# A change to a kernel

A Trainium2 kernel in raw Bass. Each change is traced through the code before it is run; then its result is given, and at the end why.

## The inputs

The reference program's inputs, by name, type and shape:

~~~text
L0_attn_u: float32 [4, 1024, 128]
L0_attn_nu_log: float32 [64]
L0_attn_theta_log: float32 [64]
L0_attn_gamma_log: float32 [64]
L0_attn_B_re: float32 [64, 128]
L0_attn_B_im: float32 [64, 128]
L0_attn_C_re: float32 [128, 64]
L0_attn_C_im: float32 [128, 64]
L0_attn_D: float32 [128, 128]
L0_ffn_ln1_w: float32 [128]
L0_ffn_ln2_w: float32 [128]
L0_ffn_wq: float32 [128, 128]
L0_ffn_wk: float32 [128, 128]
L0_ffn_wv: float32 [128, 128]
L0_ffn_wo: float32 [128, 128]
L0_ffn_gate_w: float32 [8, 128]
L0_ffn_w1: float32 [8, 256, 128]
L0_ffn_w2: float32 [8, 128, 256]
L0_ffn_w3: float32 [8, 256, 128]
~~~

## The kernel

This version passes the check below. Parts that the changes do not touch are left out, as marked.

~~~python
from contextlib import ExitStack
import numpy as np
import concourse.bass as bass
from concourse import mybir
F32 = mybir.dt.float32
BF16 = mybir.dt.bfloat16
F32R = mybir.dt.float32r
I32 = mybir.dt.int32
U32 = mybir.dt.uint32
ALU = mybir.AluOpType
ACT = mybir.ActivationFunctionType
AX_X = mybir.AxisListType.X
P = 128
B, L, H = 4, 1024, 128
NS = 64
NH, HD = 16, 8
NE, INTER = 8, 256
TILES = L // P
HQ = 4
NQ = NH // HQ
QUADS = B * NQ
HALF = 512
PARTS = 2
CROSS = PARTS * PARTS * HD
ROWS = CROSS + PARTS
ODD = 64
VW = 32
BLOCKS = B * L // HALF
EARLY = BLOCKS - 2
CAP_A, CAP_B = EARLY * HALF, 2 * HALF
TILES_A, TILES_B = 56, 24
# ... lines 32 to 37 stand in the diff
EPS = 1e-5
ROUND = 1.5 * 2.0 ** 23
TWO_PI = (6.28125, 0.0019350051879882812, 3.0199159819567e-07)
def rsqrt_seed(eng, step, v, y, t):
    step(eng.tensor_scalar(t.bitcast(I32), v.bitcast(I32), 1, None, ALU.logical_shift_right))
    step(eng.tensor_scalar(y.bitcast(I32), t.bitcast(I32), -1.0, float(0x5F3759DF), ALU.mult, ALU.add))
def rsqrt_newton(eng, step, v, y, t):
    step(eng.scalar_tensor_tensor(t, y, -0.5, y, ALU.mult, ALU.mult))
    step(eng.tensor_tensor(t, t, v, ALU.mult))
    step(eng.scalar_tensor_tensor(y, t, 1.5, y, ALU.add, ALU.mult))
def rsqrt_steps(eng, step, v, y, t):
    rsqrt_seed(eng, step, v, y, t)
    for _ in range(3):
        rsqrt_newton(eng, step, v, y, t)
def build_program(nc, x, nu2, theta2, gamma_row, b_pack, b_swap, c_re_t, c_im_t, d_t, ln1, ln2,
                  wq_t, wk_t, wv_t, wo_t, gate_t, w1_t, w3_t, w2_t, out):
    nc.disable_value_cache = True
    ctx = ExitStack()
    with ctx:
        def sb(name, shape, dt=F32):
            return ctx.enter_context(nc.sbuf_tensor(name, shape, dt))
        def sem(name):
            return ctx.enter_context(nc.semaphore(name))
        q_parts = nc.dram_tensor("q_parts", [QUADS * CROSS, HQ * L], F32).ap()
        k_parts = nc.dram_tensor("k_parts", [QUADS * CROSS, HQ * L], F32).ap()
        by_token = nc.dram_tensor("by_token", [SPARE + ROWS_A + ROWS_B, H], F32).ap()
        ps = ctx.enter_context(nc.psum_tensor("ps", [P, 8, 512], F32))
        by_expert_rows = nc.dram_tensor("by_expert_rows", [ROWS_A + ROWS_B, RW], F32).ap()
        ws = sb("ws", [P, 4, L])
        wk4 = sb("wk4", [P, 4, L])
        vall = sb("vall", [P, QUADS, TILES, HQ * HD])
        w13 = sb("w13", [P, 2, NE, INTER])
        xacc = sb("xacc", [P, B * TILES, H])
        zres = sb("zres", [P, B * TILES, H])
        att = sb("att", [P, QUADS, TILES, HQ * HD])
        wB = sb("wB", [P, 2, P])
        wC = sb("wC", [P, 2, H])
        wD = sb("wD", [P, H])
        wq = sb("wq", [P, H])
        wk = sb("wk", [P, H])
        wv = sb("wv", [P, H])
        wo = sb("wo", [P, H])
        wgate = sb("wgate", [P, NE])
        w2 = sb("w2", [P, NE, IC, H])
# ... lines 82 to 84 left out
        ident = sb("ident", [P, P])
# ... lines 86 to 93 left out
        bu_back, state_back, x_cos, x_sin = (wk4[:, i, :] for i in range(4))
# ... lines 95 to 100 left out
        prob = sb("prob", [P, 8, HALF])
        qpack = sb("qpack", [P, 2, 2, HQ // 2, HALF], F32R)
        kpack = sb("kpack", [P, 2, HQ // 2, L], F32R)
        vpad = sb("vpad", [P, 2, TILES, HQ, VW])
        smax = sb("smax", [P, 2, 2, HQ // 2, 4, 2])
        nmax = sb("nmax", [P, 2, HQ // 2, 4])
        mpart = sb("mpart", [P, 2, PARTS, HQ // 2, 4])
        mtr = sb("mtr", [HQ * 4 * PARTS, P])
        oT = sb("oT", [P, HALF])
        rden = sb("rden", [P, 4 * HQ])
# ... lines 111 to 117 left out
        run = sb("run", [P, 5, NE])
        ranks = sb("ranks", [P, 2, 4, NE])
        logit = sb("logit", [P, 4, NE])
        pick = sb("pick", [P, 2, 4, NE])
        work = sb("work", [P, 2, 4, NE])
        hot = sb("hot", [P, 4, NE])
        gap = sb("gap", [P, 4])
        weigh = sb("weigh", [P, 2, 4])
        power = sb("power", [P, 4])
        tanh = sb("tanh", [P, 4])
        slot_f = sb("slot_f", [P, 2, 4])
        slots = sb("slots", [P, 2, 4], I32)
        token = sb("token", [P, 4])
        share = sb("share", [P, 2, B * TILES])
        counts = sb("counts", [P, 3, NE])
        front = qk2[:, :, :, :].rearrange("p w a l -> p (w a l)").bitcast(F32)
        a_stage, a_T3, a_out, h_sq = (front[:, i * HALF:(i + 1) * HALF] for i in range(4))
        h_rows = front[:, 4 * HALF:4 * HALF + 4 * RW].rearrange("p (k c) -> p k c", k=4)
# ... lines 136 to 149 stand in the diff
        skipped = h_sq[:, 0:TILES_A * NE].rearrange("p (n e) -> p n e", e=NE)
        place_f = front[:, 7 * HALF:7 * HALF + 4 * TILES_A].rearrange("p (k n) -> p k n", k=4)
        row_of = front[:, 7 * HALF + 4 * TILES_A:7 * HALF + 4 * TILES_A + TILES_T]
        table = front[:, 8 * HALF - 2 * TILES_T:8 * HALF].bitcast(I32).rearrange("p (k n) -> p k n", k=2)
        x_T = ws[:, 0, :].rearrange("p (g n) -> p g n", g=2)
        flat13 = w13[:, :, :, :].rearrange("p j e c -> p (j e c)")
        gact, hid, hid_T = (prob[:, 2 * i:2 * i + 2, :].rearrange("p a (b n) -> p (a b) n", b=2) for i in range(3))
        x_in, angle_in, w_in, wl_in = sem("x_in"), sem("angle_in"), sem("w_in"), sem("wl_in")
        consts = sem("consts")
        dve_self = sem("dve_self")
        act_self = sem("act_self")
        lam_ready, sin_ready = sem("lam_ready"), sem("sin_ready")
        trig_red = sem("trig_red")
        bu_read, centred = sem("bu_read"), sem("centred")
        b_scaled = sem("b_scaled")
        u_turned, bu_done, y_done, a_turned, qk_done, v_done = (
            sem(n) for n in ("u_turned", "bu_done", "y_done", "a_turned", "qk_done", "v_done"))
        uT_saved, aT_saved = sem("uT_saved"), sem("aT_saved")
        u_ready, z_ready, z_kept, a_ready = sem("u_ready"), sem("z_ready"), sem("z_kept"), sem("a_ready")
        hi_ready = sem("hi_ready")
        lo_ready = sem("lo_ready")
        v_saved = sem("v_saved")
        parts_out = sem("parts_out")
        pack_in = [sem("pack_in0"), sem("pack_in1")]
        pads = sem("pads")
        passed = sem("passed")
        q_clear = sem("q_clear")
        vpad_in = sem("vpad_in")
        row_full, row_free = sem("row_full"), sem("row_free")
        col_full, col_free = sem("col_full"), sem("col_free")
        pv_done = sem("pv_done")
        m_split, m_placed = sem("m_split"), sem("m_placed")
        o_saved = sem("o_saved")
        zeros, zero_out = sem("zeros"), sem("zero_out")
        gp_self = sem("gp_self")
        att_st, h_read = sem("att_st"), sem("h_read")
        f_norm, f_gap, f_hot, f_tanh = (
# ... lines 187 to 193 stand in the diff
        x_turned, x_saved = sem("x_turned"), sem("x_saved")
        up_done, gate_done, hid_done, ht_done, ht_saved, down_done, y_saved = (
            sem(n) for n in ("up_done", "gate_done", "hid_done", "ht_done", "ht_saved", "down_done", "y_saved"))
        fr_full, fr_free = sem("fr_full"), sem("fr_free")
        added, late_added = sem("added"), sem("late_added")
        stored = sem("stored")
        def bank(i, n=1):
            return ps[:, i:i + n, :].rearrange("p a n -> p (a n)")
        def loop(eng, first, end):
            return nc.Fori(first, end, engines=bass.OrderedEngineSet([eng.engine]), hint_back_edge=True)
        block = ctx.enter_context(nc.Block())
        UNITS = 2 * TILES * HQ
        JOB = UNITS // 2
        PAIRS = UNITS // 2
        RING = 8
        START = 3
        TURN = 5
# ... lines 211 to 215 left out
        PV_BANK = 7
# ... lines 217 to 233 left out
        def col_pos(v, kind):
            return 1 + v + sum(len(names) for g, names in EXTRA[kind].items() if g < v // HQ)
        def item_pos(name, kind):
            g = next(g for g, names in EXTRA[kind].items() if name in names)
            return col_pos(4 * g + 3, kind) + 1 + EXTRA[kind][g].index(name)
        def col_base(i, kind):
            if kind == "plain":
                return i * TWO_PLAIN
            return (i - 2) * TWO_FRONT + (2 * TWO_PLAIN + (0 if kind == "even" else ITEMS["even"]))
        LAST_BASE = col_base(QUADS // 2 - 1, "end")
        ALL_COLS = LAST_BASE + col_pos(UNITS - 1, "end") + 1
        LAST_ROWS = (QUADS - 1) * ROW_ITEMS
        O_LAST = LAST_ROWS + pair_pos(PAIRS - 1) + 1
        FINAL_BANK = 5
        def row_banks(pos):
            return 2 * (pos % 2)
        def col_bank(pos, kind):
            return 4 + (pos + PHASE[kind]) % 3
        X_BANK, FRONT_BANK, UP_BANK, HT_BANK, Y_BANK = 0, 1, 2, 4, 6
        GROUPS_A, GROUPS = TILES_A // 4, TILES_T // 4
# ... lines 254 to 260 stand in the diff
            for b in range(B):
                sp.dma_start(xacc[:, b * TILES:(b + 1) * TILES, :],
                             x[b].rearrange("(t p) h -> p t h", p=P)).then_inc(x_in, 16)
            for dst, src in ((w13[:, 0], w1_t), (w13[:, 1], w3_t), (w2[:, :], w2_t)):
                sp.dma_start(dst, src).then_inc(wl_in, 16)
            def save_parts(b):
                for part, (ready, first) in enumerate(((hi_ready, 1), (lo_ready, 3))):
                    for w, dram in enumerate((q_parts, k_parts)):
                        sp.wait_ge(ready, b * 2 + (w + first))
                        for j in range(NQ):
                            rows = dram[bass.ds(b * (NQ * CROSS) + j * CROSS, CROSS), :]
                            if w == 0:
                                both = rows.rearrange("(g o d) (h l) -> g (d h) o l", g=PARTS, o=PARTS, h=HQ)
                            else:
                                both = rows.rearrange("(o g d) (h l) -> g (d h) o l", g=PARTS, o=PARTS, h=HQ)
                            sp.dma_start(both[part],
                                         qk2[32 * j:32 * j + 32, w, part, :].bitcast(F32).unsqueeze(1)
                                         .to_broadcast([32, PARTS, L])).then_inc(parts_out, 16)
            def load_k(n, slot):
                for par in range(2):
                    r = par * ODD
                    sp.dma_start(
                        kpack[r:r + CROSS, slot, :, :].bitcast(F32),
                        k_parts[bass.ds(n * CROSS, CROSS), :]
                        .rearrange("r (a b l) -> r a b l", b=2, l=L)[:, :, par, :]).then_inc(pack_in[slot], 16)
            def load_q(n, slot, half):
                for par in range(2):
                    r = par * ODD
                    sp.dma_start(
                        qpack[r:r + CROSS, slot, half, :, :].bitcast(F32),
                        q_parts[bass.ds(n * CROSS, CROSS), :]
                        .rearrange("r (a b l) -> r a b l", b=2, l=L)[:, :, par, half * HALF:(half + 1) * HALF]
                    ).then_inc(pack_in[slot], 16)
            def place_maxima(slot, half):
                for par in range(2):
                    r = par * ODD + CROSS
                    sp.dma_start(
# ... lines 298 to 300 left out
            with sp.Fori(0, B - 1) as b:
                save_parts(b)
            sp.wait_ge(parts_out, (B - 1) * BATCH_PARTS)
# ... lines 304 to 308 left out
            sp.wait_ge(col_free, 1)
            place_maxima(0, 0)
            sp.wait_ge(parts_out, B * BATCH_PARTS)
            def sp_quad(n, slot, base, kind):
                sp.wait_ge(col_free, base + (item_pos("m_own", kind) + 1))
                place_maxima(slot, 1)
                sp.wait_ge(col_full, base + (col_pos(JOB - 1, kind) + 1))
                load_q(n, slot, 0)
                sp.wait_ge(col_free, base + (item_pos("m_next", kind) + 1))
                place_maxima(1 - slot, 0)
                sp.wait_ge(col_full, base + (col_pos(UNITS - 1, kind) + 1))
                load_k(n, slot)
                load_q(n, slot, 1)
            with sp.Fori(0, 2) as i:
                for slot in range(2):
                    sp_quad(2 * i + (2 + slot), slot, col_base(i, "plain") + slot * COL_ITEMS, "plain")
            with sp.Fori(0, EARLY - 1) as t:
                sp_quad(2 * t + 6, 0, col_base(t + 2, "even"), "even")
                sp_quad(2 * t + 7, 1, col_base(t + 2, "odd"), "odd")
            base = col_base(QUADS // 2 - 1, "even")
            sp.wait_ge(col_free, base + (item_pos("m_own", "even") + 1))
            place_maxima(0, 1)
            sp.wait_ge(col_free, base + (item_pos("m_next", "even") + 1))
            place_maxima(1, 0)
            sp.wait_ge(col_free, LAST_BASE + (item_pos("m_own", "end") + 1))
            place_maxima(1, 1)
            def rows_of(group):
                return nc.values_load_multi_w_load_instructions(
                    table[0:1, 1, 4 * group:4 * group + 4], engines=bass.OrderedEngineSet([sp.engine]),
                    min_val=0, max_val=ROWS_A + ROWS_B - P,
                    skip_runtime_bounds_check_because="an expert has at most its region's tiles, the last one all of them")[1]
            def load_x(group):
                for k, row in enumerate(rows_of(group)):
# ... lines 342 to 349 stand in the diff
                sp.dma_start(y_two[:, t % 4 * 4:t % 4 * 4 + 4, :, :],
                             by_token[t * 2 * HALF:(t + 1) * 2 * HALF, :]
                             .rearrange("(k p s) h -> p k s h", k=4, s=2)).then_inc(y_in[t % 4], 16)
            def store(t):
                sp.wait_ge(added, 4 * t + 4)
                sp.dma_start(out[t * HALF:(t + 1) * HALF, :].rearrange("(t p) h -> p t h", p=P),
                             xacc[:, t * 4:t * 4 + 4, :]).then_inc(stored, 16)
            sp.wait_ge(scattered, 16 * 8 * EARLY)
            sp.wait_ge(f_tab, 3)
            for group in range(3):
                load_x(group)
            for group in range(GROUPS - 3):
                if group + 3 == GROUPS_A:
                    sp.wait_ge(scattered, 16 * 8 * BLOCKS)
                    sp.wait_ge(f_tab, 6)
                sp.wait_ge(x_turned, group + 1)
                sp.wait_ge(dest_ready, group + 1)
                load_x(group + 3)
            written(GROUPS_A)
            for t in range(EARLY):
# ... lines 370 to 372 left out
            for t in range(EARLY - 3, EARLY):
                store(t)
            written(GROUPS)
            for t in range(EARLY, BLOCKS):
                load_y(t)
            for t in range(EARLY, BLOCKS):
                store(t)
            sp.wait_ge(stored, 16 * BLOCKS)
        @block.gpsimd
        def _(gp):
            blank = prob[:, 0:2, :].rearrange("p a n -> p (a n)")[:, 0:4 * RW].rearrange("p (r c) -> p r c", r=4)
            gp.memset(blank[:, :, 0:H], 0.0).then_inc(zeros, 1)
            gp.memset(blank[:, :, H:H + 1], float(SPARE)).then_inc(zeros, 1)
            gp.memset(blank[:, :, H + 1:RW], -1.0).then_inc(zeros, 1)
# ... lines 387 to 392 left out
            gp.memset(ident[:, :], 0.0).then_inc(consts, 1)
# ... lines 394 to 402 left out
            gp.affine_select(out=ident[:, :], in_=ident[:, :], compare_op=ALU.not_equal, fill=1.0,
# ... lines 404 to 422 left out
            gp.memset(vpad[:, :, :, :, :], 0.0).then_inc(pads, 1)
            gp.wait_ge(pads, 3)
            gp.memset(vpad[:, :, :, :, HD:HD + 1], 1.0).then_inc(pads, 1)
            def fill_values(n, slot):
                gp.tensor_copy(vpad[:, slot, :, :, 0:HD],
                               vall[:, bass.ds(n, 1), :, :].rearrange("p a t (h d) -> p (a t) h d", h=HQ)
                               ).then_inc(vpad_in, 1)
            def normalise(dst, src, mean, rstd, n, done, by):
                gp.tensor_tensor(dst, src, mean.to_broadcast([P, TILES, H]), ALU.subtract).then_inc(centred, 1)
                gp.wait_ge(centred, n + 1)
                gp.tensor_tensor(dst, dst, rstd.to_broadcast([P, TILES, H]), ALU.mult).then_inc(done, by)
            def tiles(buf, b):
                return buf[:, bass.ds(b * TILES, TILES), :]
# ... lines 436 to 439 left out
            with gp.Fori(0, B - 1) as b:
                gp.wait_ge(u_turned, b + 1)
                normalise(u_nat.rearrange("p (t h) -> p t h", t=TILES), tiles(xacc, b + 1),
                          tiles(mvx, b + 1)[:, :, 0:1], rx[:, 1, bass.ds(b * TILES + TILES, TILES)].unsqueeze(2),
# ... lines 444 to 450 left out
            def refill(i, slot, base, kind):
# ... lines 452 to 456 left out
                gp.wait_ge(pv_done, i * (2 * UNITS) + ((slot + 1) * UNITS + RING))
# ... lines 458 to 473 left out
            def stage_attention(t):
                n0 = (t // 2) * NQ
                q0 = (t % 2) * 4
                for j in range(NQ):
                    gp.tensor_copy(
                        a_stage.rearrange("p (t j c) -> p t j c", t=4, j=NQ)[:, :, j, :],
                        att.rearrange("p n t c -> p (n t) c")[:, bass.ds(n0 * TILES + (j * TILES) + q0, 4), :]
                    ).then_inc(att_st, 1)
            def sum_h(t, base):
                step, count = chain(base)
                h = zres[:, bass.ds(t * 4, 4), :]
                step(gp.tensor_tensor(h, h, four(a_out), ALU.add))
                gp.sem_inc(h_read, 1)
                step(gp.tensor_tensor(xacc[:, bass.ds(t * 4, 4), :], xacc[:, bass.ds(t * 4, 4), :], h, ALU.add))
# ... lines 488 to 493 left out
                step(gp.tensor_scalar(var, rstd, 1.0 / H, EPS, ALU.mult, ALU.add))
                step(gp.tensor_tensor(rstd, var, power[:, :], ALU.pow))
                assert count[0] == SUM_STEPS
            def norm_h(t, base):
                step, count = chain(base + SUM_STEPS)
                for _ in range(2):
# ... lines 500 to 504 left out
                gp.tensor_tensor(h_rows[:, :, 0:H], zres[:, bass.ds(t * 4, 4), :],
                                 rstd.unsqueeze(2).to_broadcast([P, 4, H]), ALU.mult).then_inc(f_norm, 1)
# ... lines 507 to 540 left out
            def place_tokens(t, base, ranks_saved, rows):
# ... lines 542 to 547 left out
                step(gp.tensor_copy(share[:, :, bass.ds(t * 4, 4)], weigh[:, :, :]))
# ... lines 549 to 560 left out
                gp.tensor_copy(rows[:, :, H], token[:, :])
                step(gp.tensor_copy(rows[:, :, H + 1], slot_f[:, 1, :]))
                gp.sem_inc(passed, 1)
                step(gp.tensor_scalar(token[:, :], token[:, :], float(2 * HALF), None, ALU.add))
                gp.sem_inc(passed, 1)
                assert count[0] == PLACE_STEPS
            def scatter(rows):
                for k in range(4):
                    for s in range(2):
                        gp.indirect_dma_start(
                            by_expert_rows, bass.IndirectOffsetOnAxis(ap=slots[:, s, k:k + 1], axis=0),
                            rows[:, k, :], None).then_inc(scattered, 16)
# ... lines 573 to 600 left out
            def early_front(t, i):
# ... lines 602 to 614 left out
                gp.wait_ge(scattered, t * (16 * 8) + 16 * 8)
# ... lines 616 to 620 left out
            with gp.Fori(0, EARLY - 1) as t:
                halves = early_front(t, t + 2)
                next(halves)
                refill(t + 2, 0, col_base(t + 2, "even"), "even")
                next(halves)
                refill(t + 2, 1, col_base(t + 2, "odd"), "odd")
            for _ in early_front(EARLY - 1, QUADS // 2 - 1):
                pass
            done = EARLY * PER_FRONT
            make_table(0, CAP_A, 0, TILES_A, done)
            done += TABLE_STEPS
            step, _ = chain(done)
            gp.wait_ge(f_tab, 3)
            step(gp.tensor_copy(run[:, 4, :], ebase[:, 1, :]))
            done += 1
            def late(name, t):
                return LATE_POS[name, t] + 1
            def add_h(t):
                gp.wait_ge(late_sum, t - EARLY + 1)
                gp.tensor_tensor(xacc[:, t * 4:t * 4 + 4, :], xacc[:, t * 4:t * 4 + 4, :], zres[:, t * 4:t * 4 + 4, :],
                                 ALU.add).then_inc(late_added, 1)
            def place_late(t, base, rows):
                gp.wait_ge(f_hot, t + 1)
                gp.wait_ge(late_norm, t - EARLY + 1)
                place_tokens(t, base, lambda: gp.wait_ge(fr_free, late("ranks", t)), rows)
                gp.sem_inc(late_placed, 1)
                scatter(rows)
            def scatter_y(j):
                group, k = j // 4, j % 4
# ... lines 650 to 657 stand in the diff
            stage_attention(EARLY + 1)
            for j in range(TILES_T):
                if j == 6:
                    add_h(EARLY)
                if j == 12:
                    add_h(EARLY + 1)
                if j == 22:
                    place_late(EARLY, done, h_rows)
                if j == 34:
                    place_late(EARLY + 1, done + PLACE_STEPS, h_last)
                if j == 38:
                    gp.wait_ge(scattered, 16 * 8 * BLOCKS)
                    make_table(1, CAP_B, TILES_A, TILES_B, done + 2 * PLACE_STEPS)
                scatter_y(j)
        @block.scalar
        def _(act):
            loads = [(nu[:, :], nu2), (th[:, :], theta2), (gam[:, :], gamma_row.to_broadcast([P, P])),
                     (wB[:, 0, :], b_pack), (wB[:, 1, :], b_swap),
# ... lines 676 to 699 left out
            for k in range(4):
                act.dma_start(every[:, FILL * k:FILL * k + FILL, :],
                              prob[:, 0:2, :].rearrange("p a n -> p (a n)")[:, 0:4 * RW].unsqueeze(1)
                              .to_broadcast([P, FILL, 4 * RW])).then_inc(zero_out, 16)
# ... lines 704 to 706 left out
            def act_batch(b, has_next, first=False):
# ... lines 708 to 718 left out
                for half in range(2):
                    for j in range(NQ):
                        ins = act.activation(
                            vall[:, bass.ds(b * NQ + j, 1), half * 4:half * 4 + 4, :].rearrange("p a t c -> p (a t) c"),
                            ps[:, half, :].rearrange("p (t c) -> p t c", t=4)[:, :, 32 * j:32 * j + 32], ACT.Copy)
# ... lines 724 to 729 left out
            def col_copy(name, base, kind, k=None):
                pos = item_pos(name, kind)
                act.wait_ge(col_full, base + (pos + 1))
                src = ps[:, col_bank(pos, kind), :]
                if name in ("m_own", "m_next"):
                    ins = act.activation(mtr[:, :], src[0:HQ * 4 * PARTS, 0:P], ACT.Copy)
# ... lines 736 to 748 left out
            def save_o(units, half):
                act.wait_ge(pv_done, units + ((half + 1) * JOB + RING))
                act.activation(oT[:, :], bank(PV_BANK), ACT.Copy).then_inc(o_saved, 1)
# ... lines 752 to 754 left out
            def exp_group(g, base, units, kind, k=None):
                for v in range(4 * g, 4 * g + 4):
                    pos = col_pos(v, kind)
                    act.wait_ge(col_full, base + (pos + 1))
                    act.wait_ge(pv_done, units + (v + 1))
                    act.activation(prob[:, v % RING, :], bank(col_bank(pos, kind)), ACT.Exp).then_inc(col_free, 1)
# ... lines 761 to 784 left out
            act.activation(mtr[:, :], ps[0:HQ * 4 * PARTS, col_bank(0, "plain"), 0:P], ACT.Copy).then_inc(col_free, 1)
            act.wait_ge(zero_out, 16 * 4)
            for g in range(START):
                exp_group(g, 0, 0, "plain")
            with loop(act, 0, 2) as i:
                act_pair(i, ("plain", "plain"), "even")
            with loop(act, 0, EARLY - 1) as k:
                act_pair(k + 2, ("even", "odd"), "even", k)
            act_pair(QUADS // 2 - 1, ("even", "end"), None, EARLY - 1)
            def save_x(group):
                act.wait_ge(x_turned, group + 1)
                if group >= 2:
                    act.wait_ge(up_done, 4 * (group - 1))
                act.activation(x_T[:, group % 2, :], bank(X_BANK), ACT.Copy, scale=ln2c[:, 0:1]).then_inc(x_saved, 1)
            def gate(j):
                act.wait_ge(up_done, j + 1)
                if j >= 4:
                    act.wait_ge(hid_done, j - 3)
                act.activation(gact[:, j % 4, :], ps[:, UP_BANK + j % 2, 0:INTER], ACT.Silu).then_inc(gate_done, 1)
# ... lines 804 to 812 stand in the diff
                src = bank(FRONT_BANK)
                if name == "turn_a":
                    ins = act.activation(a_T3, src, ACT.Copy)
                elif name == "turn_h":
                    ins = act.activation(h_T, src, ACT.Copy, scale=ln2c[:, 0:1])
                elif name == "logits":
                    ins = act.activation(logit[:, :, :].rearrange("p t e -> p (t e)"), src[:, 0:4 * NE], ACT.Copy)
                else:
                    ins = act.activation(ranks[:, :, :, :].rearrange("p n t e -> p (n t e)"), src[:, 0:8 * NE], ACT.Copy)
                ins.then_inc(fr_free, 1)
            save_x(0)
            for j in range(TILES_T):
                gate(j)
                if j >= 2:
                    save_y(j - 2)
                if j % 4 == 2 and j + 2 < TILES_T:
                    save_x(j // 4 + 1)
                if j in LATE and LATE[j][0] != "project":
# ... lines 831 to 833 left out
            save_y(TILES_T - 2)
            save_y(TILES_T - 1)
        @block.vector
        def _(dve):
# ... lines 838 to 844 left out
            def tile(buf, b, t):
                return buf[:, bass.ds(b * TILES + t, 1), :].rearrange("p a h -> p (a h)")
            def norm_u(b):
                col = lambda a, t: a[:, bass.ds(b * TILES + t, 1)]
                for t in range(TILES):
                    dve.tensor_scalar(u_nat[:, t * H:(t + 1) * H], tile(xacc, b, t), col(mvx[:, :, 0], t),
# ... lines 851 to 915 left out
            def norm_a(step, b):
                dve.wait_ge(y_done, b + 1)
                xb = xacc[:, bass.ds(b * TILES, TILES), :].rearrange("p t h -> p (t h)")
# ... lines 919 to 931 left out
                for t in range(TILES):
                    dve.tensor_scalar(a_nat[:, t * H:(t + 1) * H], tile(xacc, b, t), mv[:, t, 0:1],
# ... lines 934 to 940 left out
            def maxima(p0, p1, base, opening=False):
                for p in range(p0, p1):
# ... lines 943 to 946 left out
                    dve.tensor_reduce(smax[:, half, :, pair, qt, kh], ps[:, first:first + 2, :], AX_X,
# ... lines 948 to 974 left out
            def finish_o(quad, half, full, o_bank, before):
                dve.wait_ge(row_full, full)
                o = bank(o_bank).rearrange("p (g c) -> p g c", c=VW)
                dve.reciprocal(rden[:, :], o[:, :, HD]).then_inc(dve_self, 1)
                dve.wait_ge(dve_self, before + 1)
                dve.tensor_tensor(
                    att[:, bass.ds(quad, 1), half * 4:half * 4 + 4, :].rearrange("p a t (h d) -> p (a t h) d", h=HQ),
                    o[:, :, 0:HD], rden[:, :].unsqueeze(2).to_broadcast([P, 4 * HQ, HD]), ALU.mult).then_inc(row_free, 1)
# ... lines 983 to 1008 left out
            start += (QUADS - 2) * PER_QUAD
            dve_quad(QUADS // 2 - 1, 0, start)
            start += PER_QUAD
            dve_quad(QUADS // 2 - 1, 1, start, last=True)
            start += 4
            def product(j):
                dve.wait_ge(gate_done, j + 1)
                dve.wait_ge(up_done, j + 1)
                if j >= 4:
                    dve.wait_ge(ht_done, j - 3)
                dve.tensor_tensor(hid[:, j % 4, :], ps[:, UP_BANK + j % 2, INTER:2 * INTER], gact[:, j % 4, :],
                                  ALU.mult).then_inc(hid_done, 1)
            def save_ht(j):
                dve.wait_ge(ht_done, j + 1)
                if j >= 4:
                    dve.wait_ge(down_done, j - 3)
                dve.tensor_copy(hid_T[:, j % 4, :], ps[:, HT_BANK + j % 2, 0:INTER]).then_inc(ht_saved, 1)
            def find_dest(group, before):
# ... lines 1027 to 1034 stand in the diff
                                         ALU.mult).then_inc(dve_self, 1)
# ... lines 1036 to 1042 stand in the diff
                    dve.wait_ge(late_added, 2)
                dve.scalar_tensor_tensor(xacc[:, t, :], y_two[:, t % 16, 0, :], share[:, 0, t:t + 1], xacc[:, t, :],
                                         ALU.mult, ALU.add).then_inc(dve_self, 1)
                dve.wait_ge(dve_self, before + 1)
                dve.scalar_tensor_tensor(xacc[:, t, :], y_two[:, t % 16, 1, :], share[:, 1, t:t + 1], xacc[:, t, :],
                                         ALU.mult, ALU.add).then_inc(added, 1)
            def late_front(t):
                h = zres[:, 4 * t:4 * t + 4, :]
                rows = h_last if t == BLOCKS - 1 else h_rows
                var, rstd, tmp = (small[:, i, 4 * (t - EARLY):4 * (t - EARLY) + 4] for i in (5, 6, 7))
                one, two = pick[:, 0, :, :], pick[:, 1, :, :]
                dve.wait_ge(fr_full, LATE_POS["project", t] + 1)
                step(dve.tensor_tensor(h, bank(FRONT_BANK).rearrange("p (k c) -> p k c", k=4), h, ALU.add))
                dve.sem_inc(fr_free, 1)
                dve.sem_inc(late_sum, 1)
                yield
                for k in range(4):
                    ins = dve.tensor_tensor_reduce(a_out[:, k * H:(k + 1) * H], h[:, k, :], h[:, k, :], 1.0 / H, EPS,
# ... lines 1061 to 1072 left out
                for k in range(4):
                    ins = dve.tensor_scalar(rows[:, k, 0:H], h[:, k, :], rstd[:, k:k + 1], None, ALU.mult)
# ... lines 1075 to 1077 left out
                if t > EARLY:
                    dve.wait_ge(late_placed, t - EARLY)
# ... lines 1080 to 1092 left out
                step(ins)
                dve.tensor_tensor(hot[:, :, :], one, two, ALU.add).then_inc(f_hot, 1)
                yield
            FRONT_AT = {EARLY: (5, 6, 7, 8, 9, 10, 11, 17, 18, 19), EARLY + 1: (8, 9, 10, 12, 13, 14, 15, 30, 31, 32)}
            fronts = {t: late_front(t) for t in FRONT_AT}
            count[0] = 0
            step = chain(start)
            combined = 0
            find_dest(0, start)
            count[0] += 2
            for j in range(TILES_T):
                product(j)
                if j >= 1:
                    save_ht(j - 1)
                if j % 4 == 1 and j + 3 < TILES_T:
                    find_dest(j // 4 + 1, start + count[0])
                    count[0] += 2
                for t, places in FRONT_AT.items():
# ... lines 1111 to 1117 stand in the diff
                            combined += 1
            save_ht(TILES_T - 1)
            for t in range(combined, B * TILES):
                combine(t, start + count[0])
                count[0] += 1
        @block.tensor
        def _(pe):
            pe.sem_inc(pv_done, RING)
            pe.sem_inc(h_read, 1)
            pe.wait_ge(consts, 13)
            pe.wait_ge(w_in, 16 * 15)
            pe.wait_ge(b_scaled, 4)
            def first_half(b, first=False):
                pe.wait_ge(u_ready, b * TILES + TILES)
                for t in range(TILES):
                    ins = pe.transpose(bank(0, 2)[:, t * P:(t + 1) * P], u_nat[:, t * H:(t + 1) * H], ident[:, :])
                ins.then_inc(u_turned, 1)
                pe.wait_ge(uT_saved, b + 1)
# ... lines 1136 to 1142 left out
            def product_y(b):
                pe.wait_ge(z_ready, b * 2 + 2)
                for t in range(TILES):
                    c = slice(t * P, (t + 1) * P)
                    o = bank(6, 2)[:, c]
                    for k, (lhs, rhs) in enumerate(((x_cos, wC[:, 0, :]), (x_sin, wC[:, 1, :]), (u_T, wD[:, :]))):
                        ins = pe.matmul(o, lhs[:, c], rhs, start=(k == 0 and t % 4 == 0), stop=(k == 2),
                                        skip_group_check=True)
                ins.then_inc(y_done, 1)
            def score_rows(p, slot, base, opening=False):
# ... lines 1153 to 1157 left out
                for par in range(2):
                    r = par * ODD
                    ins = pe.matmul(bank(first + par), qpack[r:r + ROWS, slot, half, pair, qt * P:(qt + 1) * P],
                                    kpack[r:r + ROWS, slot, pair, kh * HALF:(kh + 1) * HALF], start=True, stop=True)
                ins.then_inc(row_full, 1)
            def second_half(b, has_next):
# ... lines 1164 to 1166 left out
                for t in range(TILES):
                    ins = pe.transpose(bank(0, 2)[:, t * P:(t + 1) * P], a_nat[:, t * H:(t + 1) * H], ident[:, :])
# ... lines 1169 to 1179 left out
                for t in range(TILES):
                    c = slice(t * P, (t + 1) * P)
                    ins = pe.matmul(bank(0, 2)[:, c], a_T[:, c], wv[:, :], start=(t % 4 == 0), stop=True,
                                    skip_group_check=True)
# ... lines 1184 to 1188 left out
            with loop(pe, 0, B - 1) as b:
                second_half(b, True)
            second_half(B - 1, False)
            def free_col(base, pos):
                if not isinstance(base, int) or base + pos >= 3:
                    pe.wait_ge(col_free, base + (pos - 2))
            def score_cols(v0, v1, slot, base, kind):
                for v in range(v0, v1):
                    half, kt, head = v // JOB, v % JOB // HQ, v % HQ
                    pos = col_pos(v, kind)
                    r = head % 2 * ODD
                    free_col(base, pos)
                    pe.matmul(bank(col_bank(pos, kind)), kpack[r:r + ROWS, slot, head // 2, kt * P:(kt + 1) * P],
                              qpack[r:r + ROWS, slot, half, head // 2, :],
                              start=True, stop=True).then_inc(col_full, 1)
            def weigh_values(g, slot, base, kind):
                pe.wait_ge(col_free, base + (col_pos(4 * g + 3, kind) + 1))
# ... lines 1206 to 1215 stand in the diff
                pe.transpose(ps[0:HQ * 4 * PARTS, col_bank(pos, kind), 0:P],
                             mpart[:, :, :, :, :].rearrange("p a b c t -> p (a b c t)"),
                             ident[:, :]).then_inc(col_full, 1)
            def front_item(name, t, out, late=False):
                if name == "turn_a":
                    pe.wait_ge(att_st, t * NQ + NQ)
                    for k in range(4):
                        ins = pe.transpose(out[:, k * P:(k + 1) * P], a_stage[:, k * P:(k + 1) * P], ident[:, :])
                elif name == "project":
                    for k in range(4):
                        ins = pe.matmul(out[:, k * H:(k + 1) * H], a_T3[:, k * P:(k + 1) * P], wo[:, :],
                                        start=(k == 0), stop=True, skip_group_check=True)
                elif name == "turn_h":
                    if late:
                        pe.wait_ge(late_norm, t - EARLY + 1)
                    else:
                        pe.wait_ge(f_norm, t + 1)
# ... lines 1233 to 1238 stand in the diff
                else:
                    pe.wait_ge(f_hot, t + 1)
                    for n, square in enumerate((tri, ones)):
                        if name in ("ranks", ("prefix", "totals")[n]):
                            c = 4 * NE * n if name == "ranks" else 0
                            ins = pe.matmul(out[:, c:c + 4 * NE], square[:, :],
                                            hot[:, :, :].rearrange("p t e -> p (t e)"),
                                            start=(c == 0), stop=True, skip_group_check=True)
                return ins
            def col_item(name, t, base, kind):
                pos = item_pos(name, kind)
                free_col(base, pos)
                if name == "project":
                    pe.wait_ge(col_free, base + (item_pos("turn_a", kind) + 1))
                if name == "logits":
                    pe.wait_ge(col_free, base + (item_pos("turn_h", kind) + 1))
                front_item(name, t, bank(col_bank(pos, kind))).then_inc(col_full, 1)
            def turn_o(job, row_item, o_bank):
                pe.wait_ge(o_saved, job + 1)
                pe.wait_ge(row_free, row_item - 1)
                for t in range(4):
                    ins = pe.transpose(ps[:, o_bank, t * P:(t + 1) * P], oT[:, t * P:(t + 1) * P], ident[:, :])
# ... lines 1261 to 1329 left out
            for _ in range(4):
                pe.matmul(bank(PV_BANK), ident[:, :], flat13[:, 0:HALF], start=True, stop=True)
# ... lines 1332 to 1335 left out
            with loop(pe, 0, EARLY - 1) as t:
                pe_pair(t + 2, ("even", "odd"), "even", t)
            pe_pair(QUADS // 2 - 1, ("even", "end"), None, EARLY - 1)
            def experts_of(first):
                return nc.values_load_multi_w_load_instructions(
                    table[0:1, 0, first:first + 4], engines=bass.OrderedEngineSet([pe.engine]),
                    min_val=0, max_val=NE - 1,
                    skip_runtime_bounds_check_because="the table's experts are sums of seven comparisons")[1]
            def turn_x(group):
# ... lines 1345 to 1347 left out
                for k in range(4):
                    ins = pe.transpose(ps[:, X_BANK, k * P:(k + 1) * P], x_nat[:, group % 3, k, 0:P],
                                       ident[:, :])
                ins.then_inc(x_turned, 1)
            def up(j, e):
# ... lines 1353 to 1357 left out
                pe.matmul(bank(UP_BANK + j % 2), x_T[:, group % 2, k * P:(k + 1) * P],
                          w13[:, :, bass.ds(e, 1), :].rearrange("p n a c -> p n (a c)"),
                          start=True, stop=True).then_inc(up_done, 1)
            def turn_hid(j):
# ... lines 1362 to 1364 left out
                for c in range(IC):
                    ins = pe.transpose(ps[:, HT_BANK + j % 2, c * P:(c + 1) * P],
                                       hid[:, j % 4, c * P:(c + 1) * P], ident[:, :])
                ins.then_inc(ht_done, 1)
            def down(j, e):
# ... lines 1370 to 1372 left out
                for c in range(IC):
                    ins = pe.matmul(ps[:, Y_BANK + j % 2, 0:H], hid_T[:, j % 4, c * P:(c + 1) * P],
                                    w2[:, bass.ds(e, 1), c, :].rearrange("p a h -> p (a h)"),
                                    start=(c == 0), stop=(c == IC - 1), skip_group_check=True)
                ins.then_inc(down_done, 1)
            def late_item(name, t):
                if LATE_POS[name, t]:
                    pe.wait_ge(fr_free, LATE_POS[name, t])
                front_item(name, t, bank(FRONT_BANK), late=True).then_inc(fr_full, 1)
# ... lines 1382 to 1386 left out
            for j in range(TILES_T):
# ... lines 1388 to 1392 left out
                if j % 4 == 2 and j + 2 < TILES_T:
# ... lines 1394 to 1399 left out
            down(TILES_T - 2, expert[TILES_T - 2])
            turn_hid(TILES_T - 1)
            down(TILES_T - 1, expert[TILES_T - 1])
_OUT = ((B * L, H), "float32")
def kernel(**inputs):
    import concourse.bacc as _bacc
    from concourse.bass_utils import run_bass_kernel_spmd as _run
    g = {k.split("_", 1)[1].replace("attn_", "").replace("ffn_", ""): np.asarray(v) for k, v in inputs.items()}
    flat = np.ascontiguousarray
    by_quad = lambda w: flat(w.reshape(NQ, HQ, HD, H).transpose(0, 2, 1, 3).reshape(H, H).T)
    arrays = {
# ... lines 1411 to 1421 left out
        "w2_t": flat(g["w2"].reshape(NE, H, IC, P).transpose(3, 0, 2, 1)),
# ... lines 1423 to 1428 left out
    return r.results[0]["out"].reshape(B, L, H)
~~~

## The check

Each version is built for the chip and then run in the instruction-level simulator with its race detector on. The run must end, and the outputs must be finite and agree with the reference within bounds. A version can fail by a data race, a semaphore race, a deadlock, NaN or inf, wrong values, a read of memory that it has not written, or a refusal by the build. The simulator fills memory that was never written with NaN and refuses most reads of bytes that still belong to an earlier tile.

## Change 1, to the kernel above

~~~diff
--- before.py
+++ after.py
@@ -32,6 +32,7 @@
 TILES_T = TILES_A + TILES_B
 RW = H + 4
 SPARE = 2 * B * L
+YR = 8
 ROWS_A, ROWS_B = (NE - 1) * CAP_A + TILES_A * P, (NE - 1) * CAP_B + TILES_B * P
 BIG = 3.0e38
 IC = INTER // P
@@ -136,14 +137,14 @@
         h_T = front[:, 4 * HALF + 4 * RW:5 * HALF + 4 * RW]
         sorted_rows = vall[:, :, :, :].rearrange("p n t c -> p (n t c)")
         x_nat = sorted_rows[:, 0:12 * RW].rearrange("p (g k c) -> p g k c", g=3, k=4)
-        y_nat = sorted_rows[:, 12 * RW:12 * RW + 3 * HALF].rearrange("p (g n) -> p g n", g=3)
-        LAST = 12 * RW + 3 * HALF
+        y_nat = wk4[:, :, :].rearrange("p a (b n) -> p (a b) n", n=HALF)
+        LAST = 12 * RW
         h_last = sorted_rows[:, LAST:LAST + 4 * RW].rearrange("p (k c) -> p k c", k=4)
         top = sorted_rows[:, LAST + 4 * RW:LAST + 4 * RW + 32].rearrange("p (k e) -> p k e", k=4)
         topi = sorted_rows[:, LAST + 4 * RW + 32:LAST + 4 * RW + 64].bitcast(U32).rearrange("p (k e) -> p k e", k=4)
         topf = sorted_rows[:, LAST + 4 * RW + 64:LAST + 4 * RW + 72].rearrange("p (s k) -> p s k", s=2)
         same = sorted_rows[:, LAST + 4 * RW + 72:LAST + 4 * RW + 84].rearrange("p (g k) -> p g k", g=3)
-        dest = sorted_rows[:, LAST + 4 * RW + 84:LAST + 4 * RW + 96].bitcast(I32).rearrange("p (g k) -> p g k", g=3)
+        dest = sorted_rows[:, LAST + 4 * RW + 96:LAST + 4 * RW + 96 + TILES_T].bitcast(I32).rearrange("p (g k) -> p g k", k=4)
         y_two = (kpack[:, :, :, :].rearrange("p a b l -> p (a b l)").bitcast(F32)
                  .rearrange("p (t s h) -> p t s h", t=16, s=2))
         past = front[:, 5 * HALF + 4 * RW:5 * HALF + 4 * RW + TILES_A * NE].rearrange("p (n e) -> p n e", e=NE)
@@ -187,7 +188,7 @@
             sem(n) for n in ("f_norm", "f_gap", "f_hot", "f_tanh"))
         scattered, f_tab = sem("scattered"), sem("f_tab")
         x_loaded = [sem("x_loaded%d" % r) for r in range(3)]
-        y_out = [sem("y_out%d" % r) for r in range(3)]
+        y_out = [sem("y_out%d" % r) for r in range(YR)]
         y_in = [sem("y_in%d" % r) for r in range(4)]
         dest_ready = sem("dest_ready")
         late_sum, late_norm, late_placed = sem("late_sum"), sem("late_norm"), sem("late_placed")
@@ -254,7 +255,7 @@
         LATE = {1: ("turn_a", 6), 3: ("project", 6), 5: ("turn_a", 7), 7: ("project", 7), 13: ("turn_h", 6),
                 15: ("logits", 6), 20: ("turn_h", 7), 22: ("ranks", 6), 24: ("logits", 7), 34: ("ranks", 7)}
         LATE_POS = {item: n for n, item in enumerate(LATE.values())}
-        COMBINE = 62
+        COMBINE = 67
         scale = float(np.float32(1.0) / np.sqrt(np.float32(HD)))
         @block.sync
         def _(sp):
@@ -342,8 +343,8 @@
                     sp.dma_start(x_nat[:, group % 3, k, :],
                                  by_expert_rows[bass.ds(row, P), :]).then_inc(x_loaded[group % 3], 16)
             def written(groups):
-                for r in range(3):
-                    sp.wait_ge(y_out[r], 16 * 4 * len(range(r, groups, 3)))
+                for r in range(YR):
+                    sp.wait_ge(y_out[r], 16 * 4 * len(range(r, groups, YR)))
             def load_y(t):
                 if t >= 4:
                     sp.wait_ge(added, 4 * (t - 3))
@@ -650,8 +651,8 @@
                 gp.wait_ge(dest_ready, group + 1)
                 gp.wait_ge(y_saved, j + 1)
                 gp.indirect_dma_start(
-                    by_token, bass.IndirectOffsetOnAxis(ap=dest[:, group % 3, k:k + 1], axis=0),
-                    y_nat[:, group % 3, k * H:(k + 1) * H], None).then_inc(y_out[group % 3], 16)
+                    by_token, bass.IndirectOffsetOnAxis(ap=dest[:, group, k:k + 1], axis=0),
+                    y_nat[:, group % YR, k * H:(k + 1) * H], None).then_inc(y_out[group % YR], 16)
             gp.wait_ge(row_free, O_LAST + 2)
             stage_attention(EARLY)
             gp.wait_ge(fr_full, late("turn_a", EARLY))
@@ -804,9 +805,9 @@
             def save_y(j):
                 group = j // 4
                 act.wait_ge(down_done, j + 1)
-                if group >= 3 and j % 4 == 0:
-                    act.wait_ge(y_out[group % 3], 16 * 4 * (group // 3))
-                act.activation(y_nat[:, group % 3, j % 4 * H:(j % 4 + 1) * H],
+                if group >= YR and j % 4 == 0:
+                    act.wait_ge(y_out[group % YR], 16 * 4 * (group // YR))
+                act.activation(y_nat[:, group % YR, j % 4 * H:(j % 4 + 1) * H],
                                ps[:, Y_BANK + j % 2, 0:H], ACT.Copy).then_inc(y_saved, 1)
             def late_copy(name, t):
                 act.wait_ge(fr_full, LATE_POS[name, t] + 1)
@@ -1027,8 +1028,6 @@
                 dve.wait_ge(x_loaded[group % 3], 16 * 4 * (group // 3 + 1))
                 if group == GROUPS_A:
                     dve.wait_ge(f_tab, 6)
-                if group >= 3:
-                    dve.wait_ge(y_out[group % 3], 16 * 4 * (group // 3))
                 first, second, rows = x_nat[:, group % 3, :, H], x_nat[:, group % 3, :, H + 1], row_of[:, 4 * group:4 * group + 4]
                 dve.tensor_tensor(same[:, 0, :], second, rows, ALU.is_equal)
                 dve.scalar_tensor_tensor(same[:, 1, :], first, float(SPARE), rows, ALU.is_ge,
@@ -1036,7 +1035,7 @@
                 dve.wait_ge(dve_self, before + 1)
                 dve.tensor_tensor(same[:, 0, :], same[:, 0, :], first, ALU.add).then_inc(dve_self, 1)
                 dve.wait_ge(dve_self, before + 2)
-                dve.tensor_tensor(dest[:, group % 3, :], same[:, 0, :], same[:, 1, :], ALU.add).then_inc(dest_ready, 1)
+                dve.tensor_tensor(dest[:, group, :], same[:, 0, :], same[:, 1, :], ALU.add).then_inc(dest_ready, 1)
             def combine(t, before):
                 dve.wait_ge(y_in[t // 4 % 4], 16 * (t // 16 + 1))
                 if t == 4 * EARLY:
@@ -1111,7 +1110,7 @@
                     if j in places:
                         next(fronts[t])
                 if j >= COMBINE:
-                    for _ in range(1 + j % 2):
+                    for _ in range(2):
                         if combined < 4 * EARLY:
                             combine(combined, start + count[0])
                             count[0] += 1
@@ -1206,10 +1205,9 @@
                 for head in range(HQ):
                     v = 4 * g + head
                     kt = g % TILES
-                    ins = pe.matmul(ps[32 * head:32 * head + VW, PV_BANK, :], vpad[:, slot, kt, head, :],
-                                    prob[:, v % RING, :],
-                                    start=(kt == 0), stop=(kt == TILES - 1), skip_group_check=True)
-                ins.then_inc(pv_done, HQ)
+                    pe.matmul(ps[32 * head:32 * head + VW, PV_BANK, :], vpad[:, slot, kt, head, :],
+                              prob[:, v % RING, :],
+                              start=(kt == 0), stop=(kt == TILES - 1), skip_group_check=True).then_inc(pv_done, 1)
             def turn_maxima(job, base, pos, kind):
                 pe.wait_ge(m_split, job + 1)
                 free_col(base, pos)
@@ -1233,6 +1231,9 @@
                     for k in range(4):
                         ins = pe.transpose(out[:, k * P:(k + 1) * P], (h_last if late and t == BLOCKS - 1 else h_rows)[:, k, 0:P], ident[:, :])
                 elif name == "logits":
+                    if not late:
+                        pe.matmul(out[:, HALF // 2:HALF], ident[:, :], flat13[:, 0:HALF // 2],
+                                  start=True, stop=True, skip_group_check=True)
                     for k in range(4):
                         ins = pe.matmul(out[:, k * NE:(k + 1) * NE], h_T[:, k * P:(k + 1) * P], wgate[:, :],
                                         start=(k == 0), stop=True, skip_group_check=True)
~~~

### Trace

1. Hunks in order.
 - Constant `YR = 8`.
 - `y_nat` moves from `vall` to `wk4`. `LAST` becomes `12 * RW`. `dest` grows to one row per group.
 - `y_out` becomes 8 semaphores.
 - `COMBINE` goes 62 to 67.
 - `written` counts modulo YR.
 - `scatter_y` indexes `dest[:, group]`, `y_nat[:, group % YR]`, `y_out[group % YR]`.
 - `save_y` waits from group 8.
 - `find_dest` loses its `y_out` wait and writes `dest[:, group, :]`.
 - The DVE loop combines 2 per j.
 - `weigh_values` increments `pv_done` per matmul.
 - Early "logits" gains a matmul into columns 256:512 of its bank, reading `ident` and `flat13`.

2. Layout in `vall`. RW = 132, so `x_nat` fills 0..1584 and LAST = 1584. `h_last` is 1584..2112, `top` 2112..2144, `topi` ..2176, `topf` ..2184, `same` 2184..2196. `dest` starts at 1584 + 528 + 96 = 2208 and ends at 2288, since TILES_T = 80. It views as 20 groups of 4, and GROUPS = 20. `sorted_rows` holds 16*8*32 = 4096 elements. Nothing overlaps and nothing leaves the tensor.

3. Do these views now land on V values still needed? A quad owns 256 elements of `vall`. The old views reached from quad 12 to quad 14; the new ones lie in quads 6 to 8. `fill_values` reads quads in rising order, so the new bytes fall free earlier. Of the printed writers, `find_dest` (into `same` and `dest`) and `late_front` (into `h_last`) run on DVE after the last `dve_quad`. The writers of `top` and `topf` are in left-out lines. On the printed lines the move lowers the risk.

4. `y_nat` in `wk4`. `wk4` is [P, 4, 1024], so "p a (b n) -> p (a b) n" with n = 512 gives 8 contiguous slots of 512, matching YR. The known tenants are `bu_back, state_back, x_cos, x_sin`. Is any still read when `save_y(0)` writes? The write waits `act.wait_ge(down_done, j + 1)`. `down` is issued on PE after `second_half(B - 1, False)`, all of attention and every `product_y`, whose matmuls read `x_cos` and `x_sin`. The Trainium skill's tensor-engine page states that matmuls complete in program order, so `down_done` covers those reads. The producers of `x_cos` and `x_sin` finish before PE's `z_ready` wait. Lines 95 to 100 might name another view of `wk4`; they are left out and no printed late code uses one.

5. The ring, by hand. `save_y(0)`, group 0, writes slot 0 with no wait, the first use. j = 28 is group 7, slot 7, also first use. j = 32 is group 8: it waits `y_out[0] >= 64`, the four scatters of group 0 at 16 each. j = 64 is group 16: `y_out[0] >= 128`, groups 0 and 8. j = 76 is group 19, slot 3: `y_out[3] >= 128`, groups 3 and 11. Every reuse waits the full total of the earlier tenants.

6. Can different increments meet one of these waits? Group 8's scatters on `y_out[0]` need `gp.wait_ge(y_saved, j + 1)`, and the ACT copy behind that stands after ACT's wait for 64. So no increment beyond 64 can precede the full first four. `written(14)` waits 128 on r = 0..5 and 64 on r = 6, 7. Group 14 also increments `y_out[6]`, but only after ACT waited 64 there. Group 16 likewise follows 128 on `y_out[0]`. `written(20)` waits 192 on r = 0..3 and 128 on the rest: 3 and 2 groups. The totals agree.

7. The removed `y_out` wait in `find_dest`. It guarded `dest[:, group % 3]` against scatters still reading offsets. Each group now has its own row, written once. `scatter_y` still waits `dest_ready >= group + 1` before using `dest[:, group, k:k+1]`. Two other buffers in `find_dest`: `same` is touched by DVE alone, its steps within one call under the unchanged `dve_self` waits; `x_nat` reload is held by SP's `x_turned` and `dest_ready` waits. Nothing else hung on the removed line.

8. COMBINE. The trips j = 67..79 give 13 * 2 = 26 slots, above 4 * EARLY = 24, so all early combines finish by j = 78. Does DVE at j = 67 wait on something needing DVE later? `combine(0)` needs `load_y(0)`, which follows `written(14)` and the SP loop's last trip, group 16: `x_turned >= 17`, `dest_ready >= 17`. `find_dest(16)` runs at j = 61. `written(14)` needs tiles through 55. PE's turn of group 16 belongs near j = 62 (its exact lines are left out), and DVE has already issued `product(67)` and `save_ht(66)`. The later start makes this wait easier than 62 did. `load_y(4)` needs `added >= 4`, from combines already passed. `count[0]` still rises by one per combine and two per `find_dest`, so the `before` arguments hold.

9. `pv_done`. PE starts it at RING = 8. Exp v writes `prob[:, v % 8]` after `pv_done >= units + v + 1`. With units 0 and v = 8 that is 9: one matmul done, matmul 0, the reader of slot 0. For v = 10 it is 11: matmuls 0 to 2 done, and slot 2's reader is matmul 2. The last exp v = 63 wants 64, so matmul 55 is done, also slot 7. The per-head count is exact only if increments arrive in issue order; the four heads sit in different column tiles, and the skill's tensor page says concurrent matmuls still complete in program order. Totals per quad remain 64, so `save_o` at JOB + RING and `refill` at UNITS + RING see the same meaning.

10. The extra matmul. Operands: `ident` [P, P] F32 stationary, `flat13` [P, 256] F32 moving, output 256 fp32 columns in one bank: legal, and in PSUM as PE requires. Is the bank free? `free_col(base, pos)` stands before `front_item` in `col_item`, and `base` is not an int for looped trips, so the wait is issued; for the last pair it exceeds 3. Does it damage the logits? Its start clears the bank's bits and sets columns 256..511. Then k = 0 starts again, clearing the bank as the skill's PSUM page describes; k = 1..3 write columns 8..31 with clear bits and overwrite. The logits are unchanged. The late path skips the addition. The early copy's source columns are in left-out lines, but the result keeps columns 0..31, and `col_full` sits on the last matmul, so the reader follows the addition as well.

11. Is `flat13` loaded before that read? The columns read lie in `w13[:, 0]`, filled by SP with `wl_in`. PE already reads `flat13[:, 0:HALF]` into `bank(PV_BANK)` in program text before `pe_pair(t + 2, ...)`, and the new read covers a subset of those columns. Any `wl_in` wait covering that printed read also covers the new one; the wait itself is left out. No printed line rewrites `w13` afterwards.

12. Build rules: five more semaphores bring the printed total to 87, of the 256 on the core, of which some are reserved. No SBUF tensor was added.

13. Weighing. No fault was found on the printed lines. The riskiest new access is the ACT write of `y_nat` into `wk4`, closed by `act.wait_ge(down_done, j + 1)`; the ring reuse is closed by the `y_out[group % YR]` wait. The residue is an unseen view of `wk4` or the unseen `wl_in` wait. The forecast is that the check passes.

Verdict before the run: it passes the check (chance of passing: 90 in 100).

### Result

The version failed with a data race.

~~~text
RaceCondition: Single-core race (core 0)
WRITE(slots) without proper synchronization with prior op READ(slots) that updates scattered to 784, but this WRITE only waited on scattered >= 768.
Prior Instruction I-2550 :  PL DMACopy out=[dt.float32@by_expert_rows_set:[[132, 38912], [1, 132]]] in=[dt.float32@qk2_set+2048:[[4096, 128], [1, 132]], dt.int32@slots_set:[[8, 128], [1, 1]], R[Pool_last_index_2548]] queue=qPoolDynamic mode=Copy oob_is_err=True cce_op=AluOpType.bypass single_packet=False ant_dge_precooked=False  update:S[scattered]+=16
Current Instruction I-2667 :  PL TensorCopy out=[dt.int32@slots_set:[[8, 128], [1, 8]]] in=[dt.float32@slot_f_set:[[8, 128], [1, 8]]] 
~~~

## Trying a fix

The message sets the pool copy `slot_f` to `slots` against a `by_expert_rows` scatter that still reads `slots`. 16 * 8 * EARLY is 768, so 784 is the first scatter of `place_late(EARLY)`; the write, likely in left-out lines of `place_tokens`, is that of `place_late(EARLY + 1)` at j = 34. Before the change, `save_y(32)` and `find_dest(8)` waited `y_out[2] >= 128`. That counted group 5, whose `scatter_y(22)` and `scatter_y(23)` follow those scatters in the pool queue, and the completion of later DMAs on the same rings covers the earlier ones. `scatter_y(32)` passed that order to gpsimd. With `YR = 8`, `save_y(32)` waits only group 0's 64, and `find_dest` waits nothing. The repair must supply completion of all eight scatters, 896, before `slots` is rewritten; `place_late` can state it directly and keep the deeper ring.

~~~diff
--- before.py
+++ after.py
@@ -644,4 +644,5 @@
                 gp.wait_ge(f_hot, t + 1)
                 gp.wait_ge(late_norm, t - EARLY + 1)
+                gp.wait_ge(scattered, 16 * 8 * t)
                 place_tokens(t, base, lambda: gp.wait_ge(fr_free, late("ranks", t)), rows)
                 gp.sem_inc(late_placed, 1)
~~~

For t = EARLY the wait is 768, already reached; for EARLY + 1 it is 896, exactly the scatters issued by then, so `slots` is free. The increments beyond 896 are issued by gpsimd after this wait, and the DMAs need no later gpsimd work, so neither a semaphore race nor a deadlock should follow. The remaining risk is another order that the old `y_out` waits gave silently, or a hidden view of `wk4`; no printed line shows one. Chance of passing: 87 in 100.

The patched version passed the check.

The run confirms that the added wait closes the race and that nothing else fails the check; nothing was run on a chip. The patch cures the fault: 896 covers the reads at stake, while the 768 wait for `t = EARLY` is redundant. It gives up overlap of those scatters with the start of `place_late(EARLY + 1)`; the wait could also stand under `if j == 34:`. "`find_dest` waits nothing" is false: it keeps `dve.wait_ge(x_loaded[group % 3], ...)` and has only lost `y_out`.

## Why change 1 failed

A buffer from which a queued DMA takes its offsets may be rewritten only after a wait, or an explicit gpsimd drain, that covers that DMA's reads, directly or through the completion of later DMAs on the same rings. For `slots` between the two calls of `place_late`, no printed Pool wait gave this directly: it came through the `y_out` waits of other engines and through queue order, and the change moved the wait in `save_y` to older scatters and removed the one in `find_dest`. The Trainium skill's GPSIMD page says that consecutive Pool instructions are no barrier between Q7 cores; whether a chip would read wrong offsets here was not tried.

The trace in hindsight. Step 7 failed. It closed the removed `y_out` wait with "Nothing else hung on the removed line", after looking only at `dest`, `same` and `x_nat`, all named in `find_dest`. It assumed that a wait protects only buffers its own function touches. Step 5 likewise checked the weaker `save_y` wait only for reuse of `y_nat`. Step 13 carried this over: the residue that it named, an unseen view of `wk4` or the `wl_in` wait, was not where the fault lay.

The printed code was enough to raise the doubt, though the write of `slots` stands on left-out lines and only the message shows it. `scatter_y` joins the same Pool stream as `scatter`, and `scatter` reads the single `slots` buffer for both late blocks. Between the two calls of `place_late`, the loop's printed Pool waits are `dest_ready` and `y_saved`, beside `late_sum` in `add_h`, which runs before both. The second call adds `f_hot` and `late_norm`, and `fr_free` through the lambda. None of these names `scattered`, so, unless a left-out line waited on it, the order had to come from what stood behind them. The message settles this: the write had waited only for 768. No step visited `place_late`, `scatter` or `slots`. In the patched version the order is stated at `place_late` itself and no longer depends on the depth of the `y_out` ring.

To carry over. When a ring is deepened or a completion wait removed, follow the old wait to every earlier DMA it also covered on that queue, and check that each buffer those DMAs read, here `slots`, is still ordered before its next write by some other wait or chain of waits.
